# A change to a kernel

A Trainium2 kernel in Tile. Each change is traced through the code before it is run; then its result is given, and at the end why.

## The kernel

This version passes the check below.

~~~python
import math
from contextlib import ExitStack
import concourse.bass as bass
import concourse.tile as tile
from concourse import mybir
from concourse.masks import make_identity, make_lower_triangular, make_upper_triangular
from concourse._compat import with_exitstack
FP = mybir.dt.float32
AF = mybir.ActivationFunctionType
ALU = mybir.AluOpType
AX = mybir.AxisListType
P = 128
NH = 16
DH = 16
LN_EPS = 1e-5
DEN_EPS = 1e-6
def keep_written_order(tc):
    before = {}
    order = mybir.DependencyInfo(mybir.DependencyClass.NoSync, mybir.DependencyReason.DATA)
    for ins in list(tc.nc.cur_bb.bb.instructions):
        if ins.engine in before:
            tc.add_manual_dep(ins, before[ins.engine].name, order, reason="written order")
        before[ins.engine] = ins
@with_exitstack
def kernel_body(
    ctx: ExitStack,
    tc: tile.TileContext,
    x: bass.AP,
    w_attn: bass.AP,
    b_attn: bass.AP,
    w_proj: bass.AP,
    b_proj: bass.AP,
    omega: bass.AP,
    wgT: bass.AP,
    bg: bass.AP,
    wiT: bass.AP,
    woT: bass.AP,
    aT: bass.AP,
    bT: bass.AP,
    cT: bass.AP,
    wmod: bass.AP,
    out: bass.AP,
):
    nc = tc.nc
    B, T, C = x.shape
    KC = C // P
    M = omega.shape[1]
    E = wgT.shape[1]
    ER = aT.shape[1]
    R_ = ER // E
    F = wiT.shape[1]
    NF = F // P
    TB = 512
    NT = TB // P
    NBLK = T // TB
    NG = 4
    HG = NH // NG
    HW = 2 * DH
    CH = 8
    CG = P // 4
    W0, RHO = ER, ER + 1
    TH = TB // 2
    RG = 4
    assert M == P and KC == 2 and C == NH * DH and ER + 2 <= HW and RG * HW == P
    const = ctx.enter_context(tc.tile_pool(name="const", bufs=1))
    work = ctx.enter_context(tc.tile_pool(name="work", bufs=2))
    dram = ctx.enter_context(
        tc.tile_pool(name="dram", bufs=2, space=bass.MemoryType.DRAM)
    )
    psum = ctx.enter_context(tc.tile_pool(name="psum", bufs=4, space=bass.MemoryType.PSUM))
    def mm_tile(name):
        return psum.tile([P, TB], FP, tag="mm", name=name)
    def side_tile(name):
        return psum.tile([P, TB], FP, tag="side", name=name, bufs=2)
    N = B * NBLK
    st = {}
    def load(i, pieces=1):
        b, blk = divmod(i, NBLK)
        xt = work.tile([P, NT, C], FP, tag="xt", name=f"xt{i}", bufs=5)
        src = x[b, blk * TB : (blk + 1) * TB, :].rearrange("(t p) c -> p t c", p=P)
        n = NT // pieces
        for t in range(0, NT, n):
            nc.sync.dma_start(xt[:, t : t + n, :], src[:, t : t + n, :])
        st[i] = {"x": xt}
    w_sb = const.tile([P, KC, 3 * C], FP, name="w_sb")
    wi_sb = const.tile([P, KC, F], FP, name="wi_sb")
    wga_sb = const.tile([P, KC, E + ER], FP, name="wga_sb")
    bg_bc = const.tile([P, E], FP, name="bg_bc")
    bqk = const.tile([P, 4], FP, name="bqk")
    bv_bc = const.tile([P, C], FP, name="bv_bc")
    lb_sb = const.tile([P, F], FP, name="lb_sb")
    los = [const.tile([P, NT, RG, HW], FP, name=f"los{n}") for n in range(2)]
    om = const.tile([P, M], FP, name="om")
    wp_g = [const.tile([P, KC, C], FP, name=f"wp_g{b}") for b in range(B)]
    wo_g = [const.tile([P, NF, C], FP, name=f"wo_g{b}") for b in range(B)]
    bp_g = [const.tile([P, C], FP, name=f"bp_g{b}") for b in range(B)]
    modT = const.tile([P, 12, B], FP, name="modT")
    scale1 = const.tile([P, 2, KC, B], FP, name="scale1")
    ct_sb = const.tile([P, KC, B], FP, name="ct_sb")
    nc.sync.dma_start(ct_sb, cT.rearrange("(k p) b -> p k b", p=P))
    load(0, NT)
    wm = []
    for n in range(6):
        wm.append(work.tile([P, KC, C], FP, tag="g", name=f"wm{n}", bufs=NF))
    wmv = wmod.rearrange("(k p) n -> p k n", p=P)
    wav = w_attn.rearrange("(k p) n -> p k n", p=P)
    for n in (0, 1):
        nc.scalar.dma_start(wm[n], wmv[:, :, n * C : (n + 1) * C])
    cs = const.tile([P, KC, B], FP, name="cs")
    sig = const.tile([P, KC, B], FP, name="sig")
    nc.scalar.activation(sig, ct_sb, AF.Exp, scale=-1.0)
    nc.scalar.dma_start(bqk, b_attn[0 : 2 * C].rearrange("(c p) -> p c", p=P))
    for n in (1, 0):
        nc.scalar.dma_start(w_sb[:, :, n * C : (n + 1) * C], wav[:, :, n * C : (n + 1) * C])
    nc.vector.memset(om, -0.5)
    nc.vector.tensor_scalar_add(sig, sig, 1.0)
    nc.vector.reciprocal(sig, sig)
    nc.vector.tensor_mul(cs, ct_sb, sig)
    for j in range(HG):
        nc.sync.dma_start(om[2 * DH * j : 2 * DH * j + DH, :], omega)
    nc.sync.dma_start(w_sb[:, :, 2 * C : 3 * C], wav[:, :, 2 * C : 3 * C])
    nc.sync.dma_start(bv_bc, b_attn[2 * C : 3 * C].partition_broadcast(P))
    load(1)
    ident = const.tile([P, P], FP, name="ident")
    make_identity(nc, ident)
    lnm = const.tile([P, 1], FP, name="lnm")
    nc.vector.memset(lnm, -0.5 * math.log(M))
    mhalf = const.tile([P, NT], FP, name="mhalf")
    nc.vector.memset(mhalf, -0.5)
    def twice(ap):
        return ap.rearrange("p (j d) -> p j d", d=DH).unsqueeze(2).to_broadcast([P, HG, 2, DH])
    def halves(ap):
        return ap.rearrange("p (j s d) -> p j s d", s=2, d=DH)
    dup = work.tile([P, 2, P], FP, tag="rho", name="dup", bufs=1)
    for g in range(2):
        nc.gpsimd.tensor_copy(halves(dup[:, g, :]), twice(ident[:, g * P // 2 : (g + 1) * P // 2]))
    second_row = work.tile([P, P], FP, tag="kt", name="second_row")
    nc.vector.memset(halves(second_row[:])[:, :, 0, :], 0.0)
    nc.vector.memset(halves(second_row[:])[:, :, 1, :], 1.0)
    on_second = const.tile([P, 2], FP, name="on_second")
    nc.vector.tensor_mul(second_row, second_row, ident)
    nc.vector.tensor_reduce(on_second[:, 0:1], second_row, AX.X, ALU.add)
    nc.vector.tensor_scalar(on_second[:, 1:2], on_second[:, 0:1], -1.0, 1.0, ALU.mult, ALU.add)
    causal = [const.tile([P, P], FP, name=f"causal{n}") for n in range(2)]
    make_upper_triangular(nc, causal[0], val=1.0, diag=True)
    make_lower_triangular(nc, causal[1], val=1.0, diag=True)
    pa = [psum.tile([P, TB], FP, tag=f"pa{n}", name=f"pa{n}", bufs=1) for n in range(2)]
    spread = const.tile([2 * HW, P], FP, name="spread")
    tie = const.tile([P, E, E], FP, name="tie")
    csb = []
    def constants():
        for n in range(2):
            nc.vector.memset(pa[n], 0.0)
            nc.gpsimd.memset(los[n], 0.0)
        for b in range(B):
            csb.append(work.tile([P, KC, P], FP, tag="r", name=f"csb{b}"))
            nc.vector.tensor_copy(csb[b], cs[:, :, b : b + 1].to_broadcast([P, KC, P]))
        for n, w in ((0, W0), (1, RHO)):
            r0 = n * HW
            nc.vector.tensor_copy(
                spread[r0 : r0 + HW, :],
                ident[r0 : r0 + HW, r0 + w : r0 + w + 1].to_broadcast([HW, P]),
            )
        nc.vector.memset(tie, 0.0)
        for e in range(1, E):
            nc.vector.memset(tie[:, e, 0:e], 1.0)
    def load_more(s):
        if s == 0:
            for n in (3, 4, 2, 5):
                nc.sync.dma_start(wm[n], wmv[:, :, n * C : (n + 1) * C])
        elif s == 1:
            for b in range(B):
                nc.sync.dma_start(wp_g[b], w_proj.rearrange("(k p) n -> p k n", p=P))
                nc.sync.dma_start(bp_g[b], b_proj.partition_broadcast(P))
        elif s == 4:
            nc.sync.dma_start(wga_sb[:, :, 0:E], wgT.rearrange("(k p) n -> p k n", p=P))
            nc.sync.dma_start(wga_sb[:, :, E : E + ER], aT.rearrange("(k p) n -> p k n", p=P))
            nc.sync.dma_start(bg_bc, bg.partition_broadcast(P))
        elif s == 5:
            nc.sync.dma_start(wo_g[0], woT.rearrange("(k p) n -> p k n", p=P))
        elif s == 6:
            for j in range(RG):
                nc.sync.dma_start(lb_sb[HW * j : HW * j + ER, :], bT)
        elif s == 8:
            nc.sync.dma_start(wi_sb, wiT.rearrange("(k p) n -> p k n", p=P))
        elif s == 9:
            nc.sync.dma_start(wo_g[1], woT.rearrange("(k p) n -> p k n", p=P))
    def columns(which):
        pm = mm_tile(f"pm{which}")
        pmv = pm[:, 0 : 4 * B].rearrange("p (n b) -> p n b", b=B)
        for n in range(4):
            for k in range(KC):
                nc.tensor.matmul(
                    pmv[:, n, :],
                    wm[3 * which + n // 2][:, k, (n % 2) * P : (n % 2 + 1) * P],
                    cs[:, k, :],
                    start=(k == 0),
                    stop=(k == KC - 1),
                )
        nc.vector.tensor_copy(modT[:, 6 * which : 6 * which + 4, :], pmv)
        nc.vector.tensor_scalar_add(
            scale1[:, which], modT[:, 6 * which + 2 : 6 * which + 4, :], 1.0
        )
    def gate(b, gi):
        pg = mm_tile(f"pg{b}_{gi}")
        for k in range(KC):
            nc.tensor.matmul(
                pg[:, 0:C], csb[b][:, k, :], wm[2 + 3 * gi][:, k, :],
                start=(k == 0), stop=(k == KC - 1),
            )
        gt2 = work.tile([P, 2, C], FP, tag="rho", name=f"gate{b}_{gi}", bufs=1)
        sgn, row = gt2[:, 0, :], gt2[:, 1, :]
        nc.vector.tensor_scalar(sgn, pg[:, 0:C], 0.0, 2.0, ALU.is_ge, ALU.mult)
        nc.vector.tensor_scalar_add(sgn, sgn, -1.0)
        nc.vector.tensor_mul(row, pg[:, 0:C], sgn)
        nc.vector.scalar_tensor_tensor(row, row, 0.25, sgn, ALU.max, ALU.mult)
        if gi == 0:
            nc.vector.tensor_mul(
                wp_g[b], wp_g[b], row.unsqueeze(1).to_broadcast([P, KC, C])
            )
            nc.vector.tensor_mul(bp_g[b], bp_g[b], row)
        else:
            rows_g[b] = row
    rows_g = {}
    def gate_wo(b, f0, f1):
        for f in range(f0, f1, 2):
            nc.vector.tensor_mul(
                wo_g[b][:, f : f + 2, :], wo_g[b][:, f : f + 2, :],
                rows_g[b].unsqueeze(1).to_broadcast([P, 2, C]),
            )
    def ln_stats(src, nm):
        stats = work.tile([P, NT, 6], FP, tag="stats", name=f"stats{nm}")
        mv = work.tile([P, NT, 2], FP, tag="mv", name=f"mv{nm}")
        for t in range(NT):
            nc.vector.bn_stats(stats[:, t, :], src[:, t, :])
            nc.vector.bn_aggr(mv[:, t, :], stats[:, t, :])
        rstd = work.tile([P, NT], FP, tag="rstd", name=f"rstd{nm}")
        nc.vector.tensor_scalar_add(rstd, mv[:, :, 1], LN_EPS)
        nc.gpsimd.tensor_tensor(rstd, rstd, mhalf, ALU.pow)
        return mv, rstd
    def ln_apply(src, mv, rstd, nm):
        xh = work.tile([P, NT, C], FP, tag="xh", name=f"xh{nm}", bufs=1)
        for t in range(NT):
            nc.vector.tensor_scalar(
                xh[:, t, :], src[:, t, :], mv[:, t, 0:1], rstd[:, t : t + 1],
                ALU.subtract, ALU.mult,
            )
        return xh
    def to_channels(src, dst, b, which, nm):
        for k in range(KC):
            pt = (mm_tile if which else side_tile)(f"pt{nm}_{k}")
            for t in range(NT):
                nc.tensor.transpose(
                    pt[:, t * P : (t + 1) * P], src[:, t, k * P : (k + 1) * P], ident
                )
            parts = ((0, 1), (1, -1)) if which == 0 else ((None, 1),)
            for odd, step in parts:
                out, ins = (
                    ap if odd is None else
                    ap.rearrange("p (a o u) -> p a o u", o=2, u=P)[:, :, odd, :]
                    for ap in (dst[:, k, :], pt[:])
                )
                nc.vector.tensor_scalar(
                    out if step > 0 else out[:, :, ::-1], ins,
                    scale1[:, which, k, b : b + 1],
                    modT[:, 6 * which + k, b : b + 1],
                    ALU.mult, ALU.add,
                )
    def norm1_stats(i):
        st[i]["ln"] = ln_stats(st[i]["x"], f"a{i}")
    def norm1(i):
        s = st[i]
        s["xh"] = ln_apply(s["x"], *s["ln"], f"a{i}")
    def add_bias(i):
        s = st[i]
        nc.gpsimd.tensor_add(
            s["x"], s["x"], bp_g[i // NBLK][:].unsqueeze(1).to_broadcast([P, NT, C])
        )
    def channels1(i):
        s = st[i]
        s["hT"] = work.tile([P, KC, TB], FP, tag="hT", name=f"hT{i}", bufs=1)
        to_channels(s["xh"], s["hT"], i // NBLK, 0, f"a{i}")
        s["feat"], s["qd"] = {}, {}
    def query_key(i, n):
        s = st[i]
        pq = side_tile(f"pq{i}_{n}")
        for k in range(KC):
            nc.tensor.matmul(
                pq, w_sb[:, k, n * P : (n + 1) * P], s["hT"][:, k, :],
                start=(k == 0), stop=(k == KC - 1),
            )
        qs = work.tile([P, 2, TB], FP, tag="qs", name=f"qs{i}_{n}")
        nc.vector.tensor_scalar(
            qs[:, 0, :], pq, bqk[:, n : n + 1], 1.0 / math.sqrt(DH), ALU.add, ALU.mult
        )
        nc.scalar.activation(qs[:, 1, :], qs[:, 0, :], AF.Square)
        qd = dram.tile([2 * HG, 2, DH, TB], FP, tag="qd", name=f"qd{i}_{n}", bufs=4)
        nc.sync.dma_start(qd[:, 0], qs[:, 0, :])
        if i == 0:
            nc.scalar.dma_start(qd[:, 1], qs[:, 1, :])
        else:
            nc.sync.dma_start(qd[:, 1], qs[:, 1, :])
        s["qd"][n] = qd
    def bias_twice():
        pb = mm_tile("pb")
        for g in range(2):
            nc.tensor.matmul(pb[:, 4 * g : 4 * g + 4], dup[:, g, :], bqk, start=True, stop=True)
        st["bias"] = const.tile([P, 2, 4], FP, name="bias_twice")
        nc.vector.tensor_copy(st["bias"], pb[:, 0:8].rearrange("p (g n) -> p g n", n=4))
    def weights_twice(g, side, tag):
        wd = work.tile([P, KC, P], FP, tag=tag, name=f"wd{g}{side}", bufs=2 if tag == "y" else 1)
        c0 = side * C + g * P // 2
        for k in range(KC):
            nc.gpsimd.tensor_copy(halves(wd[:, k, :]), twice(w_sb[:, k, c0 : c0 + P // 2]))
        st["wd", g, side] = wd
    def features_at_once(g, side, tag):
        s = st[0]
        pq = mm_tile(f"pd{g}{side}")
        for k in range(KC):
            nc.tensor.matmul(
                pq, st["wd", g, side][:, k, :], s["hT"][:, k, :],
                start=(k == 0), stop=(k == KC - 1),
            )
        z = work.tile(
            [P, 2, TB], FP, tag=tag, name=f"z{g}{side}", bufs=2 if tag == "qs" else 1
        )
        nc.vector.tensor_scalar(
            z[:, 0, :], pq, st["bias"][:, g, 2 * side : 2 * side + 1], 1.0 / math.sqrt(DH),
            ALU.add, ALU.mult,
        )
        nc.scalar.activation(
            z[:, 1, :], z[:, 0, :], AF.Identity, scale=on_second[:, 0:1], bias=on_second[:, 1:2]
        )
        f = work.tile([P, TB], FP, tag=f"f{side}{g}", name=f"f0_{side}{g}", bufs=1)
        nc.vector.tensor_mul(f, z[:, 0, :], z[:, 1, :])
        s["feat"][side, g] = f
    def reload(i, n, hf):
        side, g = divmod(2 * n + hf, NG)
        f = work.tile([P, TB], FP, tag=f"f{side}{g}", name=f"f{i}_{side}{g}", bufs=1)
        nc.sync.dma_start(f, st[i]["qd"][n][hf * HG : (hf + 1) * HG].rearrange("j s d t -> (j s d) t"))
        st[i]["feat"][side, g] = f
    def values(i, t):
        s = st[i]
        if t == 0:
            s["v"] = work.tile([P, NT, NH, HW], FP, tag="v", name=f"v{i}")
            nc.gpsimd.memset(s["v"][:, :, :, DH:HW], 1.0)
        pv = side_tile(f"pv{i}_{t}")
        for k in range(KC):
            nc.tensor.matmul(
                pv[:, 0:C], s["hT"][:, k, t * P : (t + 1) * P], w_sb[:, k, 2 * C : 3 * C],
                start=(k == 0), stop=(k == KC - 1),
            )
        nc.vector.tensor_add(
            s["v"][:, t, :, 0:DH],
            pv[:, 0:C].rearrange("p (h d) -> p h d", d=DH),
            bv_bc[:].rearrange("p (h d) -> p h d", d=DH),
        )
    S, phi, turned, staged, y = {}, {}, {}, {}, {}
    def features(i, g, side):
        f = st[i]["feat"][side, g]
        pps = []
        for j in range(HG):
            pp = mm_tile(f"pp{i}_{g}{j}{side}")
            rs = slice(2 * DH * j, 2 * DH * (j + 1))
            nc.tensor.matmul(
                pp, om[rs, :], f[rs, :], start=True, stop=True, tile_position=(2 * DH * j, 0)
            )
            pps.append(pp)
        return i, g, side, pps
    def exponentials(i, g, side, pps):
        for j in range(HG):
            ph = work.tile(
                [P, TB], FP, tag=f"phi{side}", name=f"phi{i}_{g}{j}{side}", bufs=2 * HG
            )
            nc.scalar.activation(ph, pps[j], AF.Exp, bias=lnm)
            phi[i, g, side, j] = ph
    def carried(i, t):
        return (i % NBLK, t) != (NBLK - 1, NT - 1)
    def keys(i, g, t, tile):
        if not carried(i, t):
            return
        pk = tile(f"pk{i}_{g}{t}")
        for j in range(HG):
            nc.tensor.transpose(
                pk[:, j * P : (j + 1) * P], phi[i, g, 1, j][:, t * P : (t + 1) * P], ident
            )
        turned[i, g, t] = pk
    def keep_keys(i, g, t):
        if (i, g, t) in turned:
            kt = work.tile([P, HG, M], FP, tag="kt", name=f"kt{i}_{g}{t}")
            nc.scalar.copy(kt[:].rearrange("p h m -> p (h m)"), turned[i, g, t])
            turned[i, g, t] = kt
    def scores(*chunks):
        for j in range(HG):
            for i, g, t in sorted(chunks, key=lambda chunk: chunk[2] % 2):
                t0 = t * P
                for c in range(3, -1, -1) if t % 2 else range(4):
                    q0, q1 = (0, (c + 1) * CG) if t % 2 else (c * CG, P)
                    nc.tensor.matmul(
                        pa[t % 2][c * CG : (c + 1) * CG, j * P + q0 : j * P + q1],
                        phi[i, g, 1, j][:, t0 + c * CG : t0 + (c + 1) * CG],
                        phi[i, g, 0, j][:, t0 + q0 : t0 + q1],
                        start=True, stop=True,
                    )
    def mask(i, g, t):
        am = work.tile([P, HG, P], FP, tag="am", name=f"am{i}_{g}{t}")
        nc.vector.tensor_mul(
            am, pa[t % 2][:].rearrange("p (h q) -> p h q", h=HG),
            causal[t % 2][:].unsqueeze(1).to_broadcast([P, HG, P]),
        )
        staged[i, g, t] = am
    def outputs(i, g, ts):
        sums, ys = (side_tile(f"{nm}{i}_{g}{ts[0]}") for nm in ("ps", "py"))
        rows = [slice(j * HW, (j + 1) * HW) for j in range(HG)]
        v = st[i]["v"]
        before, added = [], []
        for t in ts:
            ps, kt = sums[:, (t % 2) * P : (t % 2 + 1) * P], turned.pop((i, g, t), None)
            before.append(None if i % NBLK == 0 and t == 0 else S[g])
            if kt is None:
                continue
            for j in range(HG):
                for c in range(4):
                    cg = slice(c * CG, (c + 1) * CG)
                    nc.tensor.matmul(
                        ps[cg, rows[j]], kt[:, j, cg], v[:, t, g * HG + j, :],
                        start=True, stop=True,
                    )
            S[g] = work.tile([P, P], FP, tag=f"S{g}", name=f"S{i}_{g}{t}", bufs=3)
            added.append((S[g], ps, before[-1]))
        for new, ps, old in added:
            if old is None:
                nc.vector.tensor_copy(new, ps)
            else:
                nc.vector.tensor_add(new, ps, old)
        if ts[0] == 0:
            y[g] = work.tile([P, TB], FP, tag="y", name=f"y{i}_{g}")
        for t, state in zip(ts, before):
            tok = slice(t * P, (t + 1) * P)
            py, am = ys[:, (t % 2) * P : (t % 2 + 1) * P], staged.pop((i, g, t))
            for j in range(HG):
                nc.tensor.matmul(
                    py[rows[j], :], v[:, t, g * HG + j, :], am[:, j, :],
                    start=True, stop=state is None,
                )
            if state is not None:
                for j in range(HG):
                    nc.tensor.matmul(
                        py[rows[j], :], state[:, rows[j]], phi[i, g, 0, j][:, tok],
                        start=False, stop=True,
                    )
        for t in ts:
            tok, py = slice(t * P, (t + 1) * P), ys[:, (t % 2) * P : (t % 2 + 1) * P]
            nc.scalar.copy(y[g][:, tok][:, ::-1] if t % 2 else y[g][:, tok], py)
        if ts[-1] == NT - 1:
            if g == 0:
                st[i]["ydr"] = dram.tile([NG, HG, 2, DH, TB], FP, tag="ydr", name=f"ydr{i}")
            nc.sync.dma_start(st[i]["ydr"][g].rearrange("j s d t -> (j s d) t"), y[g])
    def divide_load(i):
        s = st[i]
        den = work.tile([P, TB // CH], FP, tag="den", name=f"den{i}")
        nc.sync.dma_start(
            den, s["ydr"][:, :, 1, 0, :].rearrange("g j (c t) -> (g j) c t", c=CH)
        )
        num = work.tile([P, KC, TB], FP, tag="num", name=f"num{i}", bufs=1)
        for k in range(KC):
            nc.sync.dma_start(
                num[:, k, :],
                s["ydr"][2 * k : 2 * k + 2, :, 0].rearrange("g j d t -> (g j) d t"),
            )
        s["den"], s["yT"] = den, num
    def divide_invert(i):
        s = st[i]
        den = s["den"]
        nc.vector.tensor_scalar_add(den, den, DEN_EPS)
        nc.vector.reciprocal(den, den)
        rdr = dram.tile([NH, TB], FP, tag="rdr", name=f"rdr{i}")
        nc.sync.dma_start(rdr[:].rearrange("h (c t) -> (h c) t", c=CH), den)
        inv = work.tile([P, KC, TB], FP, tag="xh", name=f"inv{i}", bufs=1)
        for k in range(KC):
            nc.sync.dma_start(
                inv[:, k, :],
                rdr[k * 8 : (k + 1) * 8, :].unsqueeze(1).to_broadcast([8, DH, TB]),
            )
        s["inv"] = inv
    def divide(i):
        s = st[i]
        for k in range(KC):
            nc.vector.tensor_mul(s["yT"][:, k, :], s["yT"][:, k, :], s["inv"][:, k, :])
    def project(i, t0, t1):
        s = st[i]
        for t in range(t0, t1):
            po = side_tile(f"po{i}_{t}")
            for k in range(KC):
                nc.tensor.matmul(
                    po[:, 0:C], s["yT"][:, k, t * P : (t + 1) * P], wp_g[i // NBLK][:, k, :],
                    start=(k == 0), stop=(k == KC - 1),
                )
            nc.vector.tensor_add(s["x"][:, t, :], po[:, 0:C], s["x"][:, t, :])
    def norm2_stats(i):
        st[i]["ln"] = ln_stats(st[i]["x"], f"f{i}")
    def norm2(i):
        st[i]["xh"] = ln_apply(st[i]["x"], *st[i]["ln"], f"f{i}")
    def channels2(i):
        h2 = work.tile([P, KC, TB], FP, tag="h2", name=f"h2_{i}", bufs=1)
        to_channels(st[i]["xh"], h2, i // NBLK, 1, f"f{i}")
        st[i]["h2"] = h2
    def router(i):
        s = st[i]
        pr = side_tile(f"pr{i}")
        prv = pr[:, 0 : NT * (E + ER)].rearrange("p (t n) -> p t n", n=E + ER)
        for t in range(NT):
            for k in range(KC):
                for c in range(4):
                    t0 = t * P + c * CG
                    nc.tensor.matmul(
                        prv[c * CG : (c + 1) * CG, t, :],
                        s["h2"][:, k, t0 : t0 + CG], wga_sb[:, k, :],
                        start=(k == 0), stop=(k == KC - 1),
                    )
        lo = work.tile([P, NT, E, R_], FP, tag="lo", name=f"lo{i}")
        nc.vector.tensor_copy(
            lo[:].rearrange("p t e r -> p t (e r)"), prv[:, :, E : E + ER]
        )
        sc = work.tile([P, NT, E], FP, tag="sc", name=f"sc{i}")
        nc.vector.tensor_add(
            sc, prv[:, :, 0:E], bg_bc[:].unsqueeze(1).to_broadcast([P, NT, E])
        )
        red = work.tile([P, NT, 1], FP, tag="red", name=f"red{i}")
        nc.vector.tensor_reduce(red, sc, AX.X, ALU.max)
        nc.vector.tensor_tensor(sc, sc, red[:].to_broadcast([P, NT, E]), ALU.subtract)
        nc.scalar.activation(sc, sc, AF.Exp)
        s["lo"], s["sc"] = lo, sc
    def choose(i):
        s = st[i]
        lo, sc = s["lo"], s["sc"]
        tot = work.tile([P, NT, 1], FP, tag="tot", name=f"tot{i}")
        nc.vector.tensor_reduce(tot, sc, AX.X, ALU.add)
        nc.vector.reciprocal(tot, tot)
        nc.vector.tensor_mul(sc, sc, tot[:].to_broadcast([P, NT, E]))
        other = sc[:].unsqueeze(2).to_broadcast([P, NT, E, E])
        own = sc[:].unsqueeze(3).to_broadcast([P, NT, E, E])
        gt = work.tile([P, NT, E, E], FP, tag="gt", name=f"gt{i}")
        eq = work.tile([P, NT, E, E], FP, tag="eq", name=f"eq{i}")
        nc.vector.tensor_tensor(gt, other, own, ALU.is_gt)
        nc.vector.tensor_tensor(eq, other, own, ALU.is_equal)
        nc.vector.tensor_mul(eq, eq, tie[:].unsqueeze(1).to_broadcast([P, NT, E, E]))
        nc.vector.tensor_add(gt, gt, eq)
        rank = work.tile([P, NT, E], FP, tag="rank", name=f"rank{i}")
        nc.vector.tensor_reduce(rank, gt, AX.X, ALU.add)
        sel = work.tile([P, 2, NT, E], FP, tag="sel", name=f"sel{i}")
        for sl in range(2):
            nc.vector.scalar_tensor_tensor(
                sel[:, sl], rank, float(sl), sc, ALU.is_equal, ALU.mult
            )
        wt = work.tile([P, 2, NT, 1], FP, tag="wt", name=f"wt{i}")
        nc.vector.tensor_reduce(wt[:, :, :, 0], sel, AX.X, ALU.add)
        is2 = work.tile([P, NT, E], FP, tag="is2", name=f"is2{i}")
        nc.vector.tensor_scalar(is2, rank, 1.0, None, ALU.is_equal)
        nc.vector.tensor_mul(sel[:, 1], is2, wt[:, 0].to_broadcast([P, NT, E]))
        nc.vector.tensor_tensor(sel[:, 1], sel[:, 1], sel[:, 0], ALU.subtract)
        for n in range(2):
            nc.vector.tensor_mul(
                los[n][:, :, 0, 0:ER].rearrange("p t (e r) -> p t e r", r=R_),
                lo, sel[:, n].unsqueeze(3).to_broadcast([P, NT, E, R_]),
            )
        nc.vector.tensor_copy(los[0][:, :, 0, W0 : W0 + 1], wt[:, 0])
        inv = work.tile([P, NT, 1], FP, tag="iw", name=f"iw{i}")
        nc.vector.reciprocal(inv, wt[:, 0])
        nc.vector.tensor_mul(los[0][:, :, 0, RHO : RHO + 1], wt[:, 1], inv)
        for n in range(2):
            nc.vector.tensor_copy(
                los[n][:, :, 1:RG, 0 : RHO + 1],
                los[n][:, :, 0:1, 0 : RHO + 1].to_broadcast([P, NT, RG - 1, RHO + 1]),
            )
    def low_rank(i):
        s = st[i]
        s["lT"] = []
        for n in range(2):
            pl = mm_tile(f"pl{i}_{n}")
            for t in range(NT):
                nc.tensor.transpose(
                    pl[:, t * P : (t + 1) * P],
                    los[n][:, t].rearrange("p j r -> p (j r)"), ident,
                )
            lT = work.tile([P, TB], FP, tag=f"lT{n}", name=f"lT{i}_{n}", bufs=1)
            nc.scalar.copy(lT, pl)
            s["lT"].append(lT)
    def weigh(i):
        s = st[i]
        pw = []
        for n in range(2):
            pw.append(mm_tile(f"pw{i}_{n}"))
            rs = slice(HW * n, HW * (n + 1))
            nc.tensor.matmul(
                pw[n], spread[rs, :], s["lT"][0][rs, :],
                start=True, stop=True, tile_position=(HW * n, 0),
            )
        for k in range(KC):
            nc.vector.tensor_mul(s["h2"][:, k, :], s["h2"][:, k, :], pw[0])
        rho = work.tile([P, TB], FP, tag="rho", name=f"rho{i}", bufs=1)
        nc.scalar.copy(rho, pw[1])
        s["rho"], s["g"], s["unit"] = rho, {}, {}
    def low_step(s, n, banks, f0, ts):
        for j, ph in enumerate(banks):
            rs = slice(HW * j, HW * j + ER)
            nc.tensor.matmul(
                ph, lb_sb[rs, (f0 + j) * P : (f0 + j + 1) * P], s["lT"][n][rs, ts],
                start=False, stop=True, skip_group_check=True, tile_position=(HW * j, 0),
            )
    def hidden(i, u, banks=None):
        s = st[i]
        f0, t0 = RG * (u % 2), TH * (u // 2)
        ts = slice(t0, t0 + TH)
        banks = [b[:, 0:TH] for b in banks or [mm_tile(f"ph{i}_{u}{j}") for j in range(RG)]]
        for j, ph in enumerate(banks):
            f = f0 + j
            for k in range(KC):
                nc.tensor.matmul(
                    ph, wi_sb[:, k, f * P : (f + 1) * P], s["h2"][:, k, ts],
                    start=(k == 0), stop=False, skip_group_check=True,
                )
        s["unit"][u] = (banks, f0, ts)
    def first(i, u):
        s = st[i]
        banks, f0, ts = s["unit"][u]
        low_step(s, 0, banks, f0, ts)
        r = [
            work.tile([P, 2, TH], FP, tag="r", name=f"r{i}_{u}{n}") for n in range(2)
        ]
        for j, ph in enumerate(banks):
            nc.scalar.activation(r[j // 2][:, j % 2, :], ph, AF.Relu)
        s["unit"][u] = (banks, f0, ts, r)
    def second(i, u):
        s = st[i]
        banks, f0, ts, r = s["unit"].pop(u)
        low_step(s, 1, banks, f0, ts)
        for j, ph in enumerate(banks):
            f = f0 + j
            if f not in s["g"]:
                s["g"][f] = work.tile([P, TB], FP, tag="g", name=f"g{i}_{f}", bufs=NF)
            g = s["g"][f][:, ts]
            nc.vector.scalar_tensor_tensor(g, ph, 0.0, s["rho"][:, ts], ALU.max, ALU.mult)
            nc.gpsimd.tensor_add(g, g, r[j // 2][:, j % 2, :])
    def finish(i, t, tile=side_tile):
        s = st[i]
        po = tile(f"pf{i}_{t}")
        for f in range(NF):
            nc.tensor.matmul(
                po[:, 0:C], s["g"][f][:, t * P : (t + 1) * P], wo_g[i // NBLK][:, f, :],
                start=(f == 0), stop=(f == NF - 1),
            )
        nc.vector.tensor_add(s["x"][:, t, :], po[:, 0:C], s["x"][:, t, :])
    def store(i):
        b, blk = divmod(i, NBLK)
        nc.sync.dma_start(
            out[b, blk * TB : (blk + 1) * TB, :].rearrange("(t p) c -> p t c", p=P),
            st.pop(i)["x"],
        )
    def finish_last(i, t, f0, f1, banks={}):
        b, blk = divmod(i, NBLK)
        s = st[i]
        if f0 == 0:
            banks[t] = mm_tile(f"pf{i}_{t}")
        po = banks[t][:, 0:C]
        for f in range(f0, f1):
            nc.tensor.matmul(
                po, s["g"][f][:, t * P : (t + 1) * P], wo_g[b][:, f, :],
                start=(f == 0), stop=(f == NF - 1), skip_group_check=True,
            )
        if f1 == NF:
            nc.vector.tensor_add(s["x"][:, t, :], po, s["x"][:, t, :])
            r0 = blk * TB + t * P
            nc.sync.dma_start(out[b, r0 : r0 + P, :], s["x"][:, t, :])
    norm1_stats(0)
    columns(0)
    norm1(0)
    for g, side, tag in ((0, 1, "y"), (0, 0, "y"), (1, 1, "lT0"), (1, 0, "lT1")):
        weights_twice(g, side, tag)
    channels1(0)
    bias_twice()
    features_at_once(0, 1, "qs")
    features_at_once(0, 0, "qs")
    features_at_once(1, 1, "num")
    exponentials(*features(0, 0, 1))
    features_at_once(1, 0, "h2")
    constants()
    values(0, 0)
    exponentials(*features(0, 0, 0))
    query_key(0, 3)
    query_key(0, 1)
    for n, hf in ((3, 0), (1, 0), (3, 1), (1, 1)):
        reload(0, n, hf)
    values(0, 1)
    scores((0, 0, 0), (0, 0, 1))
    mask(0, 0, 0)
    mask(0, 0, 1)
    exponentials(*features(0, 1, 1))
    norm1_stats(1)
    norm1(1)
    PAIRS = NG * NT // 2
    def run_full(i, k, turn):
        a, p, q = i + 1, i - 1, i - 2
        late = a == N
        unit = None
        if (q >= 0 and k < 3) or (p >= 0 and k == 7):
            unit = (q, k + 1) if k < 3 else (p, 0)
        n = ({1: 2, 2: 0, 3: 3, 7: 1} if i == 0 else {0: 2, 1: 0, 2: 3, 7: 1}).get(k)
        if i == 0 and k == 0:
            values(0, 2)
            values(0, 3)
        if a < N and k == (i == 0):
            channels1(a)
        if p >= 0 and k == 3:
            project(p, 0, NT)
            norm2_stats(p)
        if q >= 0:
            t = ({4: 2, 5: 3} if late else {4: 0, 5: 1, 6: 2, 7: 3}).get(k)
            if t is not None:
                finish(q, t)
                if t == 3:
                    store(q)
        if p >= 0:
            if k == 4:
                channels2(p)
            elif k == 6:
                low_rank(p)
            elif k == 7:
                weigh(p)
        if unit and k == 0:
            hidden(*unit)
        if a < N and n is not None:
            query_key(a, n)
        if unit and k:
            hidden(*unit)
        if unit:
            first(*unit)
        if late and k in (1, 2):
            finish(q, k - 1)
        if i == 0:
            if k in (4, 5):
                gate(k - 4, 0)
            elif k == 6:
                columns(1)
        t = ({4: 0, 5: 1, 6: 2, 7: 3} if i == 0 else {0: 0, 1: 1, 2: 2, 7: 3}).get(k)
        if a < N and t is not None:
            values(a, t)
        turn(side_tile if unit else mm_tile)
        if unit:
            second(*unit)
    def amid(i, k):
        a, p = i + 1, i - 1
        if 0 <= p < N:
            if k == 0:
                divide_invert(p)
            elif k == 1:
                divide(p)
            elif k == 3:
                norm2(p)
        if a < N:
            for kk, n, hf in (
                (2, 2, 0), (2, 2, 1), (3, 0, 0), (3, 0, 1), (4, 3, 0), (4, 3, 1), (7, 1, 0), (7, 1, 1),
            ):
                if kk == k:
                    reload(a, n, hf)
        if i == 1:
            if 1 <= k <= 6:
                gate_wo((k - 1) // 3, *((0, 4), (4, 6), (6, 8))[(k - 1) % 3])
            if k in (0, 3):
                gate(k // 3, 1)
    def behind(i, k):
        a, p = i + 1, i - 1
        if 0 <= p < N and k == 5:
            choose(p)
        if i + 2 < N:
            if k == 1:
                load(i + 2)
            elif k == 5:
                norm1_stats(i + 2)
            elif k == 6:
                norm1(i + 2)
        if a < N and k == 6:
            if i == 0:
                add_bias(0)
            add_bias(a)
        if i < N and k == PAIRS - 1:
            divide_load(i)
    def chunk_at(n):
        i, n = divmod(n, NG * NT)
        return i, *divmod(n, NT)
    TOTAL = N * NG * NT
    for i in range(N):
        for k in range(PAIRS):
            n = (i * PAIRS + k) * 2
            g, t = k // 2, 2 * (k % 2)
            def turn(tile):
                for one in (t, t + 1):
                    keys(i, g, one, tile)
                for one in (t, t + 1):
                    keep_keys(i, g, one)
            run_full(i, k, turn)
            if k == 5 and i:
                router(i - 1)
            following = [chunk_at(m) for m in (n + 2, n + 3)] if n + 2 < TOTAL else []
            if following:
                scores(*following)
            outputs(i, g, (t, t + 1))
            gi, gg = divmod(n // NT + 1 + k % 2, NG)
            if gi < N:
                exponentials(*features(gi, gg, k % 2))
            for chunk in following:
                mask(*chunk)
            amid(i, k)
            if i == 0:
                load_more(2 * k)
                load_more(2 * k + 1)
            behind(i, k)
    p, q = N - 1, N - 2
    def other_set(name):
        return pa + [side_tile(f"{name}{n}") for n in range(2)]
    hidden(q, 1, other_set("last1"))
    first(q, 1)
    divide_invert(p)
    hidden(q, 2)
    second(q, 1)
    first(q, 2)
    hidden(q, 3, other_set("last3"))
    second(q, 2)
    first(q, 3)
    finish(q, 0, mm_tile)
    second(q, 3)
    divide(p)
    project(p, 0, NT)
    norm2_stats(p)
    norm2(p)
    finish(q, 1)
    channels2(p)
    finish(q, 2)
    router(p)
    choose(p)
    finish(q, 3)
    store(q)
    low_rank(p)
    weigh(p)
    hidden(p, 0)
    first(p, 0)
    hidden(p, 1, other_set("end1"))
    second(p, 0)
    first(p, 1)
    hidden(p, 2)
    second(p, 1)
    first(p, 2)
    hidden(p, 3, other_set("end3"))
    second(p, 2)
    first(p, 3)
    finish_last(p, 0, 0, NF)
    second(p, 3)
    finish_last(p, 1, 0, NF)
    for f0 in (0, RG):
        for t in (2, 3):
            finish_last(p, t, f0, f0 + RG)
    keep_written_order(tc)
def kernel(**inputs):
    import numpy as _np
    import concourse.bacc as _bacc
    import concourse.tile as _tile
    from concourse import mybir as _mybir
    from concourse.bass_utils import run_bass_kernel_spmd as _run
    a = {k: _np.asarray(v) for k, v in inputs.items()}
    lora_a, lora_b = a["L0_ffn_A"], a["L0_ffn_B"]
    laid = {
        "x": a["L0_attn_x"],
        "w_attn": a["L0_attn_W_attn"],
        "b_attn": a["L0_attn_b_attn"],
        "w_proj": a["L0_attn_W_proj"],
        "b_proj": a["L0_attn_b_proj"],
        "omega": a["L0_attn_omega"],
        "wgT": a["L0_ffn_Wg"].T,
        "bg": a["L0_ffn_bg"],
        "wiT": a["L0_ffn_Wi"].T,
        "woT": a["L0_ffn_Wo"].T,
        "aT": lora_a.reshape(-1, lora_a.shape[-1]).T,
        "bT": lora_b.transpose(0, 2, 1).reshape(-1, lora_b.shape[1]),
        "cT": a["L0_c"].T,
        "wmod": a["L0_wmod"],
    }
    nc = _bacc.Bacc("TRN2", target_bir_lowering=False, num_devices=1)
    arrays, args = {}, []
    for name, v in laid.items():
        v = _np.ascontiguousarray(v)
        arrays[f"in_{name}_dram"] = v
        args.append(
            nc.dram_tensor(
                f"in_{name}_dram", v.shape, _mybir.dt.from_np(v.dtype), kind="ExternalInput"
            ).ap()
        )
    shape = a["L0_attn_x"].shape
    args.append(
        nc.dram_tensor("out_0_dram", shape, _mybir.dt.float32, kind="ExternalOutput").ap()
    )
    with _tile.TileContext(nc) as tc:
        kernel_body(tc, *args)
    r = _run(nc, [arrays], core_ids=[0])
    return r.results[0]["out_0_dram"]
~~~

## The check

Each version is built for the chip and then run in the instruction-level simulator with its race detector on. The run must end, and the outputs must be finite and agree with the reference within bounds. A version can fail by a data race, a semaphore race, a deadlock, NaN or inf, wrong values, a read of memory that it has not written, or a refusal by the build. The simulator fills memory that was never written with NaN and refuses most reads of bytes that still belong to an earlier tile. Tile gives a tile its slot at its first write; tiles of one tag take their slots in the order in which the code first writes them, while other ready work may be reordered; a deadlock over slots is found when the kernel is built.

## Change 1, to the kernel above

~~~diff
--- before.py
+++ after.py
@@ -697,7 +697,6 @@
     mask(0, 0, 1)
     exponentials(*features(0, 1, 1))
     norm1_stats(1)
-    norm1(1)
     PAIRS = NG * NT // 2
     def run_full(i, k, turn):
         a, p, q = i + 1, i - 1, i - 2
@@ -711,6 +710,9 @@
             values(0, 3)
         if a < N and k == (i == 0):
             channels1(a)
+        turned_here = (i, k) in ((0, 1), (1, 0), (1, 4), (1, 6))
+        if turned_here:
+            turn(mm_tile if k < 2 else side_tile)
         if p >= 0 and k == 3:
             project(p, 0, NT)
             norm2_stats(p)
@@ -723,10 +725,14 @@
         if p >= 0:
             if k == 4:
                 channels2(p)
-            elif k == 6:
+            elif k == (6 if q >= 0 else 7):
                 low_rank(p)
-            elif k == 7:
-                weigh(p)
+        if p >= 0 and q < 0 and k == 7:
+            turn(side_tile)
+            query_key(a, n)
+            turned_here, n = True, None
+        if p >= 0 and k == 7:
+            weigh(p)
         if unit and k == 0:
             hidden(*unit)
         if a < N and n is not None:
@@ -737,15 +743,18 @@
             first(*unit)
         if late and k in (1, 2):
             finish(q, k - 1)
+        t = ({4: 0, 5: 1, 6: 2, 7: 3} if i == 0 else {0: 0, 1: 1, 2: 2, 7: 3}).get(k)
+        if a < N and t is not None:
+            values(a, t)
         if i == 0:
             if k in (4, 5):
                 gate(k - 4, 0)
             elif k == 6:
                 columns(1)
-        t = ({4: 0, 5: 1, 6: 2, 7: 3} if i == 0 else {0: 0, 1: 1, 2: 2, 7: 3}).get(k)
-        if a < N and t is not None:
-            values(a, t)
-        turn(side_tile if unit else mm_tile)
+        elif i == 1 and k in (1, 5):
+            gate(k // 4, 1)
+        if not turned_here:
+            turn(side_tile if unit else mm_tile)
         if unit:
             second(*unit)
     def amid(i, k):
@@ -764,10 +773,10 @@
                 if kk == k:
                     reload(a, n, hf)
         if i == 1:
-            if 1 <= k <= 6:
-                gate_wo((k - 1) // 3, *((0, 4), (4, 6), (6, 8))[(k - 1) % 3])
-            if k in (0, 3):
-                gate(k // 3, 1)
+            if k in (2, 3, 4):
+                gate_wo(0, *((0, 4), (4, 6), (6, 8))[k - 2])
+            elif k in (5, 6, 7):
+                gate_wo(1, *((0, 4), (4, 6), (6, 8))[k - 5])
     def behind(i, k):
         a, p = i + 1, i - 1
         if 0 <= p < N and k == 5:
@@ -811,6 +820,8 @@
             for chunk in following:
                 mask(*chunk)
             amid(i, k)
+            if i == 0 and k == 0:
+                norm1(1)
             if i == 0:
                 load_more(2 * k)
                 load_more(2 * k + 1)
~~~

### Trace

1. Hunks in order.
- H1: `norm1(1)` leaves the prologue; tag "xh" (bufs=1), tags "mv"/"rstd".
- H2: `turn` runs early at (0,1), (1,0) on "mm" and at (1,4), (1,6) on "side"; tiles pk, tag "kt".
- H3: for i=1, `low_rank(0)` moves from k=6 to k=7; `turn(side_tile)` and `query_key(2, 1)` come before `weigh(0)`; tags "mm", "side", "lT0/1", "rho", "qs", "qd".
- H4: `values` moves above `gate`/`columns`; `gate(b, 1)` moves into `run_full` at i=1, k=1 and 5; the late `turn` is guarded.
- H5: `gate_wo` moves to k=2..4 and 5..7; reads `rows_g` (tag "rho", bufs=1), writes wo_g.
- H6: `norm1(1)` is placed after `amid(0, 0)`.

The shape of x is not printed. `gate(k - 4, 0)` and `wo_g[1]` give B=2. The trace assumes N≥3, which `query_key(a, n)` at (1,7) needs; `n` is the same 1 that the old guarded call used.

2. H1/H6, "xh". Is xh a1 written before its reader, and does the single slot cycle? Written order: xh a0 (read by `channels1(0)` in the prologue), xh a1 after `amid(0,0)`, read by `channels1(1)` at `k == (i == 0)`, so k=1. The next tile is xh a2 at `behind(0,6)`, read at (1,0), then inv0 at `amid(1,0)`. Each reader is written before the next tile's first write. `norm1(1)` reads mv a1 and rstd a1; the next "mv" tile is a2 at `behind(0,5)` with bufs=2, so nothing overtakes it. `add_bias(1)` changes x1 only at `behind(0,6)`, after the read.

3. H2, operands of the early turn. `keys` reads `phi[i, g, 1, j]`. `gi, gg = divmod(n // NT + 1 + k % 2, NG)` with side `k % 2`: at (0,7), n=14 gives 3+1+1=5, so (1,1) side 1; at (0,5), n=10 gives 4, so (1,0) side 1; at (1,1), n=18 gives 6, so (1,2) side 1; at (1,3), n=22 gives 7, so (1,3) side 1. Turns at (1,0), (1,4), (1,6), (1,7) use g=0, 2, 3, 3, all written earlier. (0,1) uses phi[0,0,1] from the prologue. Every early turn finds its keys.

4. H2, "kt" slots (bufs=2). Each turn writes two kt tiles, read by the TensorE matmuls of `outputs` in the same k. The early turn of k follows `outputs` of k-1 in written order, so both slots have their readers queued ahead. Nothing else takes "kt" after `second_row`.

5. H2, PSUM slots. At (0,1): `channels1(1)` takes two "side" tiles, freed by VectorE `tensor_scalar`; the turn takes two "mm" tiles. The four earlier "mm" tiles are pp of `features`, freed by the Exp activations written before. At (1,0) the same holds. At (1,4): the turn takes both "side" slots after sums and ys of (1,3), freed by the VectorE add and the ScalarE copy of that `outputs`; `channels2(0)` uses "mm" (`which`=1); `outputs` takes "side" after `keep_keys` frees pk. At (1,6) `low_rank` is skipped since q=-1 makes the test `k == 7`. Each slot is released by an instruction written earlier.

6. H3, (1,7) by hand. `low_rank(0)`: pl0, pl1 on "mm", freed by `nc.scalar.copy(lT, pl)`; los was written by `choose(0)` at `behind(1,5)`. Turn: pk, pk on "side", freed by `keep_keys`. `query_key(2,1)`: pq on "side", reads hT2 from (1,0), freed by the `tensor_scalar` into qs. `n = None` suppresses the second call. `weigh(0)`: pw0, pw1 on "mm". `hidden(0,0)` takes four "mm": two from pl, two from pw, the last freed by `nc.scalar.copy(rho, pw[1])`, which needs the "rho" slot. `reload(2,1,·)` in `amid(1,7)` still follows the qd write. The slot for rho0 is the open question.

7. H4/H5, "rho" with one slot. Written order at i=1: gate0_1 at `run_full(1,1)`, read by `gate_wo(0,…)` in `amid` k=2,3,4; gate1_1 at `run_full(1,5)`, after the last of those, read by `gate_wo(1, …)` with `[k - 5]` at k=5 (0,4), k=6 (4,6), k=7 (6,8). Then `rho = work.tile([P, TB], FP, tag="rho", name=f"rho{i}", bufs=1)` in `weigh(0)` at `run_full(1,7)`. In the passing code `1 <= k <= 6` ended the last read of `rows_g[1]` at `amid(1,6)`, before `weigh`. Now the third read, `gate_wo(1, 6, 8)`, sits in `amid(1,7)`, written after `run_full(1,7)`. Can rho0 get its slot without that read? No: gate1_1 holds the slot until `gate_wo(1,6,8)` ends.

8. Can that read run first? `gate_wo` is `nc.vector.tensor_mul`. `keep_written_order(tc)` adds an edge from each instruction to the one written before it on its engine. In `run_full(1,7)`, unit is (0,0), and `second(0,0)` issues `nc.vector.scalar_tensor_tensor(g, ph, 0.0, s["rho"][:, ts], ALU.max, ALU.mult)`, which reads rho0. It is written before `amid(1,7)`, so `gate_wo(1,6,8)` is ordered behind it on VectorE. The Trainium skill, "PSUM — Partial Sum Buffer", states that the VectorE and ScalarE queues are strict FIFO. The cycle: the ScalarE copy into rho0 needs the release of gate1_1; the release needs `gate_wo(1,6,8)`; that follows the `scalar_tensor_tensor` of `second`; that needs rho0. A second loop exists too: `mask` and the adds of `outputs(1,3)` precede `amid(1,7)` on VectorE and depend on TensorE work queued behind `hidden(0,0)`, which needs the pw1 bank. No schedule breaks it.

9. H4, remaining. `values` before `gate` at i=0, k=4..6 uses "side" against "mm", with no shared data. `gate(0,1)` at (1,1) reads csb[0] and wm[5], loaded at `load_more(0)`. The csb tiles hold both "r" slots until `gate(1,1)` at (1,5); the first r tiles come in `first(0,0)` at (1,7), later. wm[5] frees its "g" slot at (1,5), and wm[3], wm[4] at (0,6), before g tiles in `second(0,0)`. wo_g[0] and wo_g[1] are loaded at (0,2) and (0,4); `finish(0, 0)` first reads wo_g[0] at i=2, after its gating ends at (1,4). No operand or engine changes, and no pool grows.

10. Weighing. Steps 2 to 6 and 9 close. Steps 7 and 8 give a cycle over the single "rho" slot that holds on every schedule, given the written-order edges. A deadlock over slots is found when the kernel is built, so it comes before any run and before any value is compared. The forecast is a deadlock at (1,7), between `weigh(0)` and `gate_wo(1,6,8)`.

Verdict before the run: it deadlocks (chance of passing: 3 in 100).

### Result

The version deadlocked.

~~~text
DeadlockException: Deadlock detected!
Tile rho0_2674 (needed by I-2675, InstTensorCopy from kernel.py::602) is waiting for a slot of tag 'rho' of pool 'work' (bufs=1); all of that tag's slots are held by gate1_1_2288.
Tile ph0_03_2679 (needed by I-2686, InstMatmult from kernel.py::619) is waiting for a slot of tag 'mm' of pool 'psum' (bufs=4); all of that tag's slots are held by ph0_00_2676, ph0_01_2677, ph0_02_2678, pw0_1_2670.
If the tiles on a line above must be live at the same time, raise bufs= for their tag or give some of them another tag.
  line 912, in kernel: with _tile.TileContext(nc) as tc:
~~~

## Trying a fix

Steps 7 and 8 found this fault. rho0_2674 from `weigh(0)` waits for gate1_1_2288, held until `gate_wo(1, 6, 8)` in `amid(1, 7)`; ph0_03_2679 waits behind pw0_1_2670. The repair must end that gating by `amid(1, 6)`.

~~~diff
--- before.py
+++ after.py
@@ -776,6 +776,6 @@
             if k in (2, 3, 4):
                 gate_wo(0, *((0, 4), (4, 6), (6, 8))[k - 2])
-            elif k in (5, 6, 7):
-                gate_wo(1, *((0, 4), (4, 6), (6, 8))[k - 5])
+            elif k in (5, 6):
+                gate_wo(1, *((0, 4), (4, 8))[k - 5])
     def behind(i, k):
         a, p = i + 1, i - 1
~~~

All eight slices of `wo_g[1]` are gated once, four at k=5 and four at k=6, so the last reader of gate1_1 is written before `weigh(0)` and rho0 can take the slot. The copy of pw0_1 then frees its bank. No tile or slot is added. The remaining risk is a second fault among the early turns or moved `norm1(1)` that the deadlock hid; their written order shows none. Chance of passing: 90 in 100.

The patched version passed the check.

The pass confirms that ending the gating of `wo_g[1]` at k=6 cures the fault, with the early turns, the moved `norm1(1)` and the new place of `gate(1, 1)` kept; the patched version was not run on a chip. It gives up the change's third gating trip, so k=6 carries two multiplies. A separate tag for `gt2` would also part the two tiles, at the cost of more SBUF; it was not run. The try's sentence that the repair "must end that gating by `amid(1, 6)`" is therefore too strict: that holds only while the two tiles share the one slot and `weigh(0)` keeps its place, and even then a gating written in `run_full(1, 7)` ahead of `weigh(0)` would do. No single hunk is proven alone.

## Why change 1 failed

With `bufs=1`, the last reader of a tile must be able to run before the next tile's first write. The rule comes from the slots and from the order that `keep_written_order` imposes on each engine. Before the change, `1 <= k <= 6` ended the gating at `amid(1, 6)`, ahead of `weigh(0)`; that line protected these tiles.

On a chip. The build stops while the instructions are being ordered, so no program exists and nothing reaches a chip.

The trace in hindsight. Steps 7 and 8 decided it. The message's second line also confirms step 6's count: one pw tile plus three ph tiles fill the four "mm" slots. Two details are false, neither bearing on the verdict. Step 9 has the csb tiles hold both "r" slots until (1,5), but csb[0] is last read by `gate(0, 1)` at (1,1), so only csb[1] is held that long. Step 4 gives every turn two kt tiles, but `keys` returns early where `carried` is false, so a turn over t=2, 3 in the last block of a batch writes one. Step 1 rested on an unprinted shape, "assumes N≥3". The message bears that out: it names tiles written after the unguarded `query_key(a, n)` at i=1, k=7, which needs block 2 to exist. The patched version keeps the early turns, the moved `norm1(1)`, the reordered `values`, the later `low_rank` and both gates in `run_full`, and it passed, which bears out the verdicts of steps 2 to 6 and 9 in the simulator.

To carry over. When calls are shifted to other loop trips, list for each tag whose tiles move against each other the place, by trip and within the trip, of the last read of one tile and of the first write of the tile that needs its slot, which with `bufs=1` is the next one. Where written order is enforced per engine, a last read that stands on its engine behind an instruction that depends on that later tile closes a cycle.
